# A change to a kernel

A Trainium2 kernel in raw Bass. Each change is traced through the code before it is run; then its result is given, and at the end why.

## The inputs

From the reference program:

~~~python
kernel_name = 'mk_gnn_resnorm_d4_gnn_r16_2a0c18'
~~~

The reference program's inputs, by name, type and shape:

~~~text
x: float32 [6250, 128]
src: int32 [100000]
dst: int32 [100000]
edge_attr_16: float32 [100000, 16]
edge_type_8: int32 [100000]
edge_weight: float32 [100000]
L0_gnn_W: float32 [128, 128]
L0_gnn_edge_w: float32 [16, 128]
L0_gnn_b: float32 [128]
L1_gnn_weight: float32 [8, 128, 128]
L1_gnn_bias: float32 [128]
L2_gnn_mlp_w1: float32 [256, 64]
L2_gnn_mlp_b1: float32 [64]
L2_gnn_mlp_w2: float32 [64, 1]
L2_gnn_mlp_b2: float32 [1]
L2_gnn_conv_w: float32 [128, 128]
L2_gnn_conv_b: float32 [128]
L3_gnn_W1: float32 [4, 128, 128]
L3_gnn_b1: float32 [4, 128]
L3_gnn_W2: float32 [4, 128, 128]
L3_gnn_b2: float32 [4, 128]
~~~

## The kernel

This version passes the check below. Parts that the changes do not touch are left out, as marked.

~~~python
from contextlib import ExitStack
import concourse.bass as bass
# ... lines 3 to 8 stand in the diff
P = 128
D = 128
HID = 64
EDIM = 16
RELS = 8
LAYERS = 4
# ... lines 15 to 20 stand in the diff
    E = src.shape[0]
    NG = -(-E // GE)
    NIT = NG // 2
    FULL = E // GE
    TAIL = E - FULL * GE
    TAILP = TAIL // TPG
    NB = -(-N // P)
    NPAD = NB * P
    CB = 7
    NCH = NB // CB
# ... lines 31 to 37 stand in the diff
        def sem(name):
# ... lines 39 to 60 stand in the diff
        srci = sb("srci", [P, NG * TPG + 2 * TPG], I32)
# ... lines 62 to 68 stand in the diff
        ews = sb("ews", [P, 2, TPG])
        stT = sb("stT", [P, CW])
        y = sb("y", [P, CW])
        sq = sb("sq", [P, CW])
        xn = sb("xn", [P, CW])
        xTs = sb("xTs", [P, CW])
        ident = sb("ident", [P, P])
        pcol = sb("pcol", [P, 1])
        stat = sb("stat", [P, 4, CB])
        dinv = sb("dinv", [P, NB])
        droot = sb("droot", [P, NB])
# ... lines 80 to 91 stand in the diff
        b0r = sb("b0r", [P, D])
        b1r = sb("b1r", [P, D])
# ... lines 94 to 97 left out
        l3b2r = sb("l3b2r", [P, D])
        l3b1c = sb("l3b1c", [P, 1])
# ... lines 100 to 105 stand in the diff
        ps4 = ctx.enter_context(nc.psum_tensor("ps4", [P, 2048], F32))
        s_load = sem("s_load")
        s_wload = sem("s_wload")
        s_xload = sem("s_xload")
        s_fill = sem("s_fill")
        s_iota = sem("s_iota")
        s_ident = sem("s_ident")
        s_chain = sem("s_chain")
        s_prep = sem("s_prep")
        s_plan = sem("s_plan")
# ... lines 116 to 121 stand in the diff
        r_oh = sem2("r_oh")
# ... lines 123 to 133 stand in the diff
        s_ew = sem2("s_ew")
        s_msg = sem2("s_msg")
        m_idx = sem2("m_idx")
        m_gath = sem2("m_gath")
# ... lines 138 to 153 left out
        d_sq = sem("d_sq")
        d_v = sem("d_v")
        d_out = sem("d_out")
        def phase(name, steps, kinds):
            p = {kind: sem(f"{name}_{kind}") for kind in kinds.split()}
            return {**p, "steps": steps, "centred": steps - 3, "varied": steps - 1}
        norm = "dv sq xn xs "
        N0 = phase("n0", 0, "xn t2 xT tb ev dma stored")
# ... lines 162 to 169 stand in the diff
        l_o = sem("l_o")
        l_acc = sem("l_acc")
        l_xo = sem("l_xo")
        l_dma = sem("l_dma")
        l_stored = sem("l_stored")
        def pass_waits(eng):
            eng.sem_inc(s_gate, 1)
        def as_row(v):
            return v.rearrange("(a n) -> a n", a=1)
        def window(base, w):
            if isinstance(w, int) and w == 0:
                return bass.ds(base, P)
            at = nc.s_assert_within(base + w * P, 0, MAXBASE, skip_runtime_bounds_check_because=
                                    "more than one window only from base 0")
            return bass.ds(at, P)
        def window_count(eng):
            return (eng.value_load(nwini[0:1, 0:1], min_val=1, max_val=NB),
# ... lines 187 to 192 stand in the diff
        def _(sp):
            sp.wait_ge(s_fill, 1)
            for r, a in ((RSRC, src), (RDST, dst), (RTYP, edge_type), (RWGT, edge_weight)):
# ... lines 196 to 201 stand in the diff
                sp.dma_start(EWb[j * EDIM:(j + 1) * EDIM, j, :], edge_w[:, :]).then_inc(s_wload, 16)
            loads = [(W0s[:, :], W0[:, :]), (W1s[:, :, :], W1r.rearrange("r i o -> i r o")),
# ... lines 204 to 208 left out
                     (mb2r[:, :], as_row(mlp_b2).broadcast_to([P, 1]))]
            for o, i in loads:
# ... lines 211 to 218 stand in the diff
                sp.dma_start(rows_of(xw_rows, c), blocks(msg[:, 0, 0:CW])).then_inc(N0["dma"], 16)
                sp.wait_ge(N0["dma"], 16 * c + 16)
                sp.sem_inc(N0["stored"], 1)
# ... lines 222 to 227 left out
            with sp.Fori(0, NIT - 1) as it:
                for b in range(2):
# ... lines 230 to 235 stand in the diff
                    if k % 2:
                        sp.wait_ge(N1["dmb"], 16 * (c * 3 + k // 2) + 16)
                        sp.sem_inc(N1["storedb"], 1)
                    else:
                        sp.wait_ge(N1["dma"], 16 * (c * 4 + k // 2) + 16)
                        sp.sem_inc(N1["stored"], 1)
                for k in range(CB):
                    ready, done, per = ((N1["ev"], N1["dma"], 4), (N1["eva"], N1["dmb"], 3))[k % 2]
                    sp.wait_ge(ready, c * per + k // 2 + 2)
                    pass_waits(sp)
                    sp.dma_start(ht[bass.ds(c * CB + k, 1)].rearrange("a p n -> (a p) n"), msg[:, k % 2, :]).then_inc(done, 16)
# ... lines 247 to 252 stand in the diff
                sp.dma_start(rows_of(a_rows, c), msg[:, 0, 0:CB * HID].rearrange("p (b f) -> p b f", f=HID)).then_inc(N2["dma"], 16)
                sp.wait_ge(N2["eva"], c + 1)
                pass_waits(sp)
# ... lines 256 to 258 left out
                sp.sem_inc(N2["stored"], 1)
            nwin, more = window_count(sp)
# ... lines 261 to 264 left out
            with sp.Fori(0, NIT) as it:
# ... lines 266 to 268 left out
                for b in range(2):
                    with sp.If(more > 0):
                        with sp.Fori(1, more + 1) as w:
# ... lines 272 to 308 stand in the diff
                    pool.wait_ge(idx_ready[b], it + 1)
                    pass_waits(pool)
                    for j in range(TPG):
                        pool.indirect_dma_start(G[:, b, j * width:(j + 1) * width], None, table[:, :],
                                                bass.IndirectOffsetOnAxis(ap=idx[:, b, j:j + 1], axis=0)
                                                ).then_inc(gathered[b], 16)
# ... lines 315 to 329 left out
            zero_acc(d_t, 1)
            pool.wait_ge(d_out, 16)
# ... lines 332 to 347 stand in the diff
                act.copy(idx[:, b, :], lists[:, bass.ds(it * (2 * TPG) + b * TPG, TPG)]).then_inc(idx_ready[b], 1)
            def index_round(R, lists, l=0):
# ... lines 350 to 355 stand in the diff
                act.wait_ge(p["dv"], c * p["steps"] + p["varied"])
                act.activation(stat[:, 2, :], stat[:, 1, :], ACT.Sqrt).then_inc(p["sq"], 1)
                act.wait_ge(p["xn"], c + 1)
# ... lines 359 to 377 left out
            with act.Fori(0, NCH) as c:
                stage_acc(N1, c)
                norm_steps(N1, c)
                transposed(N1, c)
                for k in range(1, CB, 2):
# ... lines 383 to 389 stand in the diff
                norm_steps(N2, c)
                transposed(N2, c)
                act.wait_ge(N2["tb"], c + 1)
# ... lines 393 to 404 left out
            with act.Fori(0, NIT) as it:
                for b in range(2):
                    turned_onehots(b, it * nwin)
                for b in range(2):
# ... lines 409 to 412 left out
                    act.activation(hid[:, b, :], G[:, b, 0:TPG * HID], ACT.Gelu).then_inc(m_gelu[b], 1)
                    stage_idx(b, it + 1, m_gelu, it, m_idx, srci)
                    act.wait_ge(m_dot[b], it * 2 + 2)
# ... lines 416 to 422 stand in the diff
                norm_steps(N3, c)
# ... lines 424 to 431 stand in the diff
                    act.wait_ge(l_o, l * NCH + c + 1)
# ... lines 433 to 438 stand in the diff
        def _(pe):
            pe.wait_ge(s_ident, 1)
            for r in range(4):
# ... lines 442 to 445 left out
                for j in range(TPG):
                    m = pe.transpose(ps4[:, j * P:j * P + NG], v[0:NG, j, :], ident[0:NG, 0:NG])
# ... lines 448 to 454 stand in the diff
            def turn_chunk(source, done):
                for k in range(CB):
# ... lines 457 to 465 left out
            def segment_sums(rows, b, q0):
                window_sums(rows, b, q0)
                with pe.If(more > 0):
                    with pe.Fori(1, more + 1) as w:
                        window_sums(rows, b, q0 + w)
# ... lines 471 to 479 stand in the diff
                pe.sem_inc(m_exp[b], 1)
            with pe.Fori(0, NCH) as c:
                pe.wait_ge(N0["xn"], c + 1)
# ... lines 483 to 489 left out
            with pe.Fori(0, NIT) as it:
# ... lines 491 to 498 left out
                                      EWb[:, 4 * h:4 * h + 4, :].rearrange("p j f -> p (j f)"), start=True, stop=True)
                    m.then_inc(s_ew[b], 1)
# ... lines 501 to 506 stand in the diff
                pe.wait_ge(N1["xn"], c + 1)
                turn_chunk(xn, N1["t2"])
                pe.wait_ge(N1["xT"], c + 1)
                for k in range(CB):
                    if k % 2:
                        pe.wait_ge(N1["eva"], c * 3 + k // 2 + 1)
                    else:
                        pe.wait_ge(N1["ev"], c * 4 + k // 2 + 1)
                    for h in range(2):
# ... lines 516 to 522 stand in the diff
                pe.wait_ge(N2["xn"], c + 1)
                turn_chunk(xn, N2["t2"])
                pe.wait_ge(N2["xT"], c + 1)
# ... lines 526 to 562 left out
            for b in range(2):
                pe.wait_ge(m_dacc[b], NIT * nwin + 1)
# ... lines 565 to 582 stand in the diff
                        m = pe.matmul(psA[:, lo:hi], WA[:, :], acc[:, bass.ds(c * CW + lo, hi - lo)], start=True, stop=True)
                    m.then_inc(l_h, 1)
# ... lines 585 to 593 left out
        def _(dve):
            chain = [0]
            def link(ins):
                chain[0] += 1
                ins.then_inc(s_chain, 1)
                dve.wait_ge(s_chain, chain[0])
            for r in range(4):
                if r == RDST:
# ... lines 602 to 607 stand in the diff
            dve.memset(one11[:, :], 1.0)
            dve.memset(onec[:, :], 1.0)
            dve.memset(X[:, (NB - 1) * P:NPAD], 0.0).then_inc(s_fill, 1)
            for b in range(2):
                dve.sem_inc(r_acc[b], 1)
# ... lines 613 to 623 stand in the diff
            dve.sem_inc(s_prep, 1)
            link(dve.tensor_copy(raw[RTYP], raw[RTYP].bitcast(I32)))
# ... lines 626 to 632 left out
            lists = ((RSRC, srci), (RDST, dstf), (RTYP, reli), (RWGT, wedge))
            for r, to in lists:
# ... lines 635 to 637 left out
                dve.sem_inc(s_pe, 1)
            dve.wait_ge(s_pt, 5)
# ... lines 640 to 645 stand in the diff
            link(dve.tensor_copy(basei[:, :], base))
# ... lines 647 to 650 left out
            nwin, more = window_count(dve)
# ... lines 652 to 677 left out
            def add_sums(b, base, w, q, q0):
                last_add(r_acc, b, w, q, q0)
# ... lines 680 to 691 stand in the diff
                        if messages:
                            dve.wait_ge(R.gathered[b], it * (16 * TPG) + 16 * TPG)
                            dve.wait_ge(s_ew[b], it + 1)
                            dve.tensor_tensor(msg[:, b, :], G[:, b, :], ps4[:, b * GE:(b + 1) * GE], ALU.mult).then_inc(s_msg[b], 1)
                        add_sums(b, bases[b], 0, q, q)
                        with dve.If(more > 0):
                            with dve.Fori(1, more + 1) as w:
                                make_onehots(b, bases[b], w, it, qw + w, weights)
                                add_sums(b, bases[b], w, q + w, q)
            def spread(ap):
                return ap.unsqueeze(1).broadcast_to([P, CB, D])
# ... lines 703 to 726 left out
                dve.tensor_tensor(blocks(xn[:, :]), y3, per_node(stat[:, 3, :]), ALU.mult).then_inc(p["xn"], 1)
            def chunk(table, c):
                return table[:, bass.ds(c * CW, CW)]
            dve.wait_ge(s_xload, 32)
            with dve.Fori(0, NCH) as c:
                dve.tensor_copy(xn[:, :], chunk(X, c)).then_inc(N0["xn"], 1)
                dve.wait_ge(N0["tb"], c + 1)
                dve.wait_ge(N0["stored"], c + 1)
                dve.tensor_copy(msg[:, 0, 0:CW], ps4[:, 0:CW]).then_inc(N0["ev"], 1)
# ... lines 736 to 741 stand in the diff
                step(dve.tensor_tensor(y[:, :], psA[:, 0:CW], chunk(X, c), ALU.add))
                step(dve.tensor_tensor(blocks(y[:, :]), blocks(y[:, :]), spread(b0r[:, :]), ALU.add))
                normalise(N1, c, step, k)
                for k in range(0, CB, 2):
                    dve.wait_ge(N1["tb"], c * CB + k + 1)
# ... lines 747 to 753 stand in the diff
                step(dve.tensor_tensor(blocks(y[:, :]), blocks(psA[:, 0:CW]), spread(b1r[:, :]), ALU.add))
# ... lines 755 to 766 left out
            def add_degrees(b, base, w, q, q0, first):
                last_add(m_dacc, b, 0 if first else w, q, q0)
                dve.wait_ge(m_deg[b], q + 1)
                at = acc[0:1, window(base, w)]
# ... lines 771 to 802 left out
            dve.tensor_tensor(blocks(XT2[:, :]), blocks(XT2[:, :]), dinv[:, :].unsqueeze(2).broadcast_to([P, NB, D]),
# ... lines 804 to 811 stand in the diff
                step(dve.tensor_tensor(y[:, :], psA[:, 0:CW], chunk(XT2, c), ALU.add))
                step(dve.tensor_tensor(blocks(y[:, :]), blocks(y[:, :]), per_node(dinv[:, bass.ds(c * CB, CB)]), ALU.mult))
# ... lines 814 to 834 stand in the diff
                normalise(NF, c, step, k)
                dve.wait_ge(NF["xn"], c + 1)
                pass_waits(dve)
# ... lines 838 to 852 left out
    for i, (shape, dtype) in enumerate(_OUTS):
# ... lines 854 to 859 left out
~~~

## The check

Each version is built for the chip and then run in the instruction-level simulator with its race detector on. The run must end, and the outputs must be finite and agree with the reference within bounds. A version can fail by a data race, a semaphore race, a deadlock, NaN or inf, wrong values, a read of memory that it has not written, or a refusal by the build. The simulator fills memory that was never written with NaN and refuses most reads of bytes that still belong to an earlier tile.

## Change 1, to the kernel above

~~~diff
--- before.py
+++ after.py
@@ -3,6 +3,8 @@
 from concourse import mybir
 F32 = mybir.dt.float32
 I32 = mybir.dt.int32
+F16 = mybir.dt.float16
+BF16 = mybir.dt.bfloat16
 ALU = mybir.AluOpType
 ACT = mybir.ActivationFunctionType
 AXX = mybir.AxisListType.X
@@ -15,6 +17,11 @@
 TPG = 8
 GE = TPG * P
 EPS = 1e-5
+TB = 32
+KS = 4
+BT = 5
+BE = BT * P
+EXACT = 256
 def gnn_program(nc, x, src, dst, edge_attr, edge_type, edge_weight, W0, edge_w, b0, W1r, bias1,
                 mlp_w1, mlp_b1, mlp_w2, mlp_b2, conv_w, conv_b, L3W1, L3b1, L3W2, L3b2, out):
     N = x.shape[0]
@@ -31,7 +38,16 @@
     CW = CB * P
     LASTROWS = N - (NB - 1) * P
     MAXBASE = NPAD - P
+    NT = NPAD // TB
+    SG = -(-NB // KS)
+    BN = SG * TB
+    TS = KS * BN
+    NCB = 14
+    CC = NCB * TB
+    NCI = NT // (2 * NCB)
+    PADDED = NG * GE - E
     assert NG == 2 * NIT and NG == FULL + 1 and TAIL % TPG == 0 and NB == CB * NCH
+    assert NT == 4 * NIT and NT == 2 * NCB * NCI and TAIL > EXACT and E >= BE
     with ExitStack() as ctx:
         def sb(name, shape, dt=F32):
             return ctx.enter_context(nc.sbuf_tensor(name, shape, dt))
@@ -39,22 +55,44 @@
             return ctx.enter_context(nc.semaphore(name))
         def sem2(name):
             return [sem(f"{name}{b}") for b in range(2)]
-        def scratch(name, shape):
-            return nc.dram_tensor(name, shape, F32, kind="Internal").ap()
+        def scratch(name, shape, dt=F32):
+            return nc.dram_tensor(name, shape, dt, kind="Internal").ap()
         xw_rows = scratch("xw_rows", (NPAD, D))
         ht_rows = scratch("ht_rows", (NPAD * RELS, D))
         a_rows = scratch("a_rows", (NPAD, HID))
         b_rows = scratch("b_rows", (NPAD, HID))
         xt_rows = scratch("xt_rows", (NPAD, D))
         x_rows = scratch("x_rows", (NPAD, D))
-        iota = sb("iota", [P, NPAD])
-        X = sb("X", [P, NPAD])
-        XT2 = sb("XT2", [P, NPAD])
+        x_keep = scratch("x_keep", (NPAD, D))
+        key_rows = scratch("key_rows", (E, 3))
+        A_rows = scratch("A_rows", (NT, P, TS), BF16)
+        big = sb("big", [P, 3 * NPAD + 6 * GE])
+        iota = big[:, 0:NPAD]
+        XT2 = big[:, NPAD:2 * NPAD]
+        X = big[:, 2 * NPAD:3 * NPAD]
+        G, onehot, msg = (big[:, 3 * NPAD + k * 2 * GE:3 * NPAD + (k + 1) * 2 * GE].rearrange("p (b n) -> p b n", b=2)
+                          for k in range(3))
+        Aring = big[:, 0:NCB * TS].bitcast(BF16).rearrange("p (r m t n) -> p r m t n", r=2, m=NCB, n=TB)
         acc = sb("acc", [P, NPAD])
-        G = sb("G", [P, 2, GE])
-        onehot = sb("onehot", [P, 2, GE])
-        msg = sb("msg", [P, 2, GE])
-        hid = sb("hid", [P, 2, TPG * HID])
+        xsb = sb("xsb", [P, NB * 3 * D // 2])
+        xs = xsb[:, :].bitcast(BF16).rearrange("p (t k f) -> p t k f", k=3, f=D)
+        taken = [0]
+        def part(words):
+            taken[0] += words
+            return xsb[:, taken[0] - words:taken[0]]
+        ohS = part(BT * KS * P).bitcast(BF16).rearrange("p (u n) -> p u n", u=2)
+        ohB = part(BT * BN).bitcast(BF16).rearrange("p (u n) -> p u n", u=2)
+        Astage = part(TS).bitcast(BF16).rearrange("p (u s k n) -> p u s k n", u=2, s=SG, k=KS)
+        hid = part(2 * TPG * HID).rearrange("p (b n) -> p b n", b=2)
+        EWb = part(TPG * D).rearrange("p (j f) -> p j f", j=TPG)
+        W1s = part(RELS * D).rearrange("p (r f) -> p r f", r=RELS)
+        iotaS = sb("iotaS", [P, KS * P], F16)
+        iotaB = sb("iotaB", [P, BN], F16)
+        keys = sb("keys", [P, 2, BT, 3])
+        kk = sb("kk", [P, 2, BT])
+        starts = sb("starts", [1, 2, NT + 4])
+        starti = sb("starti", [1, NT + 4], I32)
+        densei = sb("densei", [1, 1], I32)
         attr = sb("attr", [P, 2, TPG * EDIM])
         attrT = sb("attrT", [P, 2, P])
         bwin = sb("bwin", [P, 2, HID])
@@ -62,7 +100,7 @@
         reli = sb("reli", [P, NG * TPG], I32)
         dstf = sb("dstf", [P, NG * TPG])
         wedge = sb("wedge", [P, NG * TPG])
-        ewt = sb("ewt", [P, NG * TPG])
+        ewt = wedge
         idx = sb("idx", [P, 2, TPG], I32)
         zed = sb("zed", [P, 2, TPG])
         tanhz = sb("tanhz", [P, 2, TPG])
@@ -80,12 +118,11 @@
         onec = sb("onec", [P, 1])
         small = sb("small", [P, 8])
         rowf = sb("rowf", [1, 4, NG])
+        badrow = sb("badrow", [1, 4])
         basei = sb("basei", [1, NG], I32)
         nwini = sb("nwini", [1, 2], I32)
         one11 = sb("one11", [1, 1])
         W0s = sb("W0s", [P, D])
-        EWb = sb("EWb", [P, TPG, D])
-        W1s = sb("W1s", [P, RELS, D])
         W2s = sb("W2s", [P, 2 * HID + D])
         WA = sb("WA", [P, D])
         WB = sb("WB", [P, D])
@@ -100,6 +137,11 @@
         l3b2c = sb("l3b2c", [P, 1])
         raw = [XT2[:, k * GE:(k + 1) * GE] for k in range(4)]
         RSRC, RDST, RTYP, RWGT = range(4)
+        atmost = XT2[:, 4 * GE:5 * GE]
+        counts = XT2[:, 5 * GE:5 * GE + NT]
+        keyraw = acc[:, 0:3 * GE].rearrange("p (e k) -> p e k", k=3)
+        next1 = acc[:, 3 * GE:4 * GE]
+        nextx = acc[:, 4 * GE:5 * GE]
         xchunks = X[:, :].rearrange("p (b f) -> p b f", f=D)
         psS = [ctx.enter_context(nc.psum_tensor(f"psS{b}", [P, 512], F32)) for b in range(2)]
         psA = ctx.enter_context(nc.psum_tensor("psA", [P, 1024], F32))
@@ -116,6 +158,22 @@
         s_pt = sem("s_pt")
         s_pe = sem("s_pe")
         s_zero = sem("s_zero")
+        c_keys = sem("c_keys")
+        c_list = sem("c_list")
+        c_ge = sem("c_ge")
+        c_cnt = sem("c_cnt")
+        c_start = sem("c_start")
+        b_keys = sem2("b_keys")
+        b_kk = sem("b_kk")
+        b_oh = sem2("b_oh")
+        b_bank = sem("b_bank")
+        b_ev = sem("b_ev")
+        b_dma = sem2("b_dma")
+        b_free = sem2("b_free")
+        a_ready = sem2("a_ready")
+        a_done = sem2("a_done")
+        a_add = sem2("a_add")
+        x_s = sem("x_s")
         s_gate = sem("s_gate")
         r_idx = sem2("r_idx")
         r_ohraw = sem2("r_ohraw")
@@ -123,11 +181,14 @@
         r_seg = sem2("r_seg")
         r_acc = sem2("r_acc")
         class Round:
-            def __init__(self, name, number, weighted=0):
+            def __init__(self, number, weighted, gathered, first):
                 self.g0 = number * NIT
                 self.w0 = weighted * NIT
-                self.gathered = sem2(name + "_gath")
-        R0, R1, R2b, R3 = Round("r0", 0), Round("r1", 1, 0), Round("r2b", 2, 1), Round("r3", 3)
+                self.gathered = gathered
+                self.d0 = first * NIT
+        r_gath = sem2("r_gath")
+        l_gath = sem2("l_gath")
+        R0, R1, R2b, R3 = Round(0, 0, r_gath, 0), Round(1, 0, r_gath, 1), Round(2, 1, r_gath, 2), Round(3, 0, l_gath, 0)
         s_attr = sem2("s_attr")
         s_attrp = sem2("s_attrp")
         s_attrT = sem2("s_attrT")
@@ -162,8 +223,7 @@
         N1 = phase("n1", 8, norm + "st t1 t2 xT tb ev eva dma dmb stored storedb")
         N2 = phase("n2", 8, norm + "st t1 t2 xT tb ev eva eva2 dma dmb stored")
         N3 = phase("n3", 10, norm + "st t1 t2 eva dma stored")
-        NF = phase("nf", 7, norm + "dma dmb")
-        l_x2 = sem("l_x2")
+        NF = phase("nf", 7, norm + "dma")
         l_w = sem("l_w")
         l_h = sem("l_h")
         l_relu = sem("l_relu")
@@ -187,6 +247,10 @@
                     eng.value_load(nwini[0:1, 1:2], min_val=0, max_val=NB - 1))
         def blocks(ap):
             return ap.rearrange("p (b f) -> p b f", f=D)
+        def dense_flag(eng):
+            return eng.value_load(densei[0:1, 0:1], min_val=0, max_val=1)
+        R1N, R2N = 0, NIT
+        NSTEP = 2 * NIT
         ALLW = 16 * (TPG + 11)
         block = ctx.enter_context(nc.Block())
         @block.sync
@@ -196,6 +260,9 @@
                 v = raw[r] if r == RWGT else raw[r].bitcast(I32)
                 sp.dma_start(v[0:FULL, :], a[0:FULL * GE].rearrange("(g e) -> g e", e=GE)).then_inc(s_load, 16)
                 sp.dma_start(v[FULL:FULL + 1, 0:TAIL], as_row(a[FULL * GE:E])).then_inc(s_load, 16)
+            for v, shift in ((next1.bitcast(I32), 1), (nextx.bitcast(I32), EXACT)):
+                sp.dma_start(v[0:FULL, :], dst[shift:FULL * GE + shift].rearrange("(g e) -> g e", e=GE)).then_inc(s_load, 16)
+                sp.dma_start(v[FULL:FULL + 1, 0:TAIL - shift], as_row(dst[FULL * GE + shift:E])).then_inc(s_load, 16)
             sp.dma_start(blocks(X[:, 0:(NB - 1) * P]), x[0:(NB - 1) * P, :].rearrange("(b p) f -> p b f", p=P)).then_inc(s_xload, 16)
             sp.dma_start(X[0:LASTROWS, (NB - 1) * P:NPAD], x[(NB - 1) * P:N, :]).then_inc(s_xload, 16)
             for j in range(TPG):
@@ -211,8 +278,11 @@
                 sp.dma_start(o, i).then_inc(s_wload, 16)
             def rows_of(table, c):
                 return table.rearrange("(b p) f -> p b f", p=P)[:, bass.ds(c * CB, CB), :]
-            for s in (N0["stored"], N1["stored"], N1["storedb"], N2["stored"], N3["stored"], l_stored):
+            for s in (N0["stored"], N1["stored"], N1["storedb"], N2["stored"], N3["stored"], l_stored, *b_free):
                 sp.sem_inc(s, 1)
+            sp.wait_ge(c_keys, 1)
+            sp.dma_start(key_rows[0:FULL * GE, :].rearrange("(g e) k -> g (e k)", e=GE), acc[0:FULL, 0:3 * GE]).then_inc(c_list, 16)
+            sp.dma_start(key_rows[FULL * GE:E, :].rearrange("(a e) k -> a (e k)", a=1), acc[FULL:FULL + 1, 0:3 * TAIL]).then_inc(c_list, 16)
             with sp.Fori(0, NCH) as c:
                 sp.wait_ge(N0["ev"], c + 2)
                 pass_waits(sp)
@@ -230,6 +300,23 @@
                     load_attr(b, it, it * 2 + b, P)
             load_attr(0, NIT - 1, NG - 2, P)
             load_attr(1, NIT - 1, NG - 1, TAILP)
+            def load_keys(u, m):
+                start = sp.value_load(starti[0:1, bass.ds(m, 1)], min_val=0, max_val=E - BE)
+                sp.dma_start(keys[:, u, :, :], key_rows[bass.ds(start, BE), :].rearrange("(p j) k -> p j k", j=BT)
+                             ).then_inc(b_keys[u], 16)
+            def block_traffic(n0):
+                with sp.Fori(0, NIT) as it:
+                    n = it + n0
+                    for u in range(2):
+                        sp.wait_ge(b_oh[u], n + 2)
+                        pass_waits(sp)
+                        load_keys(u, n * 2 + 2 + u)
+                    for u in range(2):
+                        sp.wait_ge(b_dma[u], n * 16 + 16)
+                        sp.sem_inc(b_free[u], 1)
+            sp.wait_ge(c_start, 1)
+            for u in range(2):
+                load_keys(u, u)
             ht = ht_rows.rearrange("(b p r) f -> b p (r f)", p=P, r=RELS)
             with sp.Fori(0, NCH) as c:
                 def stored(k):
@@ -247,6 +334,7 @@
                     if k:
                         stored(k - 1)
                 stored(CB - 1)
+            block_traffic(R1N)
             with sp.Fori(0, NCH) as c:
                 sp.wait_ge(N2["ev"], c + 2)
                 pass_waits(sp)
@@ -272,37 +360,43 @@
                             load_window(b, bases[b], w, it * nwin + w)
             sp.wait_ge(d_v, 2)
             sp.dma_start(xt_rows.rearrange("(b p) f -> p b f", p=P), blocks(XT2[:, :])).then_inc(d_out, 16)
+            block_traffic(R2N)
             with sp.Fori(0, NCH) as c:
                 sp.wait_ge(N3["xn"], c + 1)
                 pass_waits(sp)
-                sp.dma_start(rows_of(x_rows, c), blocks(xn[:, :])).then_inc(N3["dma"], 16)
-                sp.wait_ge(N3["dma"], 16 * c + 16)
+                for table in (x_rows, x_keep):
+                    sp.dma_start(rows_of(table, c), blocks(xn[:, :])).then_inc(N3["dma"], 16)
+                sp.wait_ge(N3["dma"], 32 * c + 32)
                 sp.sem_inc(N3["stored"], 1)
-            with sp.Fori(0, LAYERS) as l:
-                sp.dma_start(WA[:, :], L3W1[bass.ds(l, 1)].rearrange("a i o -> (a i) o")).then_inc(l_w, 16)
-                sp.dma_start(WB[:, :], L3W2[bass.ds(l, 1)].rearrange("a i o -> (a i) o")).then_inc(l_w, 16)
-                sp.dma_start(l3b2r[:, :], L3b2[bass.ds(l, 1), :].broadcast_to([P, D])).then_inc(l_w, 16)
-                sp.dma_start(l3b1c[:, :], L3b1[bass.ds(l, 1), :].rearrange("a f -> f a")).then_inc(l_w, 16)
-                sp.dma_start(l3b2c[:, :], L3b2[bass.ds(l, 1), :].rearrange("a f -> f a")).then_inc(l_w, 16)
-                with sp.Fori(0, NCH) as c:
-                    sp.wait_ge(l_xo, l * NCH + c + 1)
-                    pass_waits(sp)
-                    sp.dma_start(rows_of(x_rows, c), blocks(y[:, :])).then_inc(l_dma, 16)
-                    sp.wait_ge(l_dma, (l * NCH + c) * 16 + 16)
-                    sp.sem_inc(l_stored, 1)
-                sp.wait_ge(l_acc, l * NCH + NCH)
-                pass_waits(sp)
+            sp.wait_ge(N3["xs"], NCH)
+            for u in range(2):
+                sp.wait_ge(b_dma[u], 16 * NSTEP)
+            dense = dense_flag(sp)
+            with sp.If(dense > 0):
+                with sp.Fori(0, LAYERS) as l:
+                    with sp.Fori(0, NCI) as i:
+                        for r in range(2):
+                            sp.wait_ge(a_done[r], l * NCI + i + 1)
+                            pass_waits(sp)
+                            for h in range(2):
+                                half = NCB // 2
+                                sp.dma_start(Aring[:, r, h * half:(h + 1) * half, :, :].rearrange("p m t n -> p m (t n)"),
+                                             A_rows[bass.ds(i * (2 * NCB) + r * NCB + h * half, half), :, :].rearrange("m p c -> p m c")
+                                             ).then_inc(a_ready[r], 16)
+            sp.wait_ge(l_stored, LAYERS * NCH + 1)
+            sp.dma_start(blocks(X[:, :]), x_keep.rearrange("(b p) f -> p b f", p=P)).then_inc(s_xload, 16)
+            sp.dma_start(blocks(XT2[:, :]), x_rows.rearrange("(b p) f -> p b f", p=P)).then_inc(s_xload, 16)
             sp.wait_ge(NF["xs"], NCH)
             sp.dma_start(out[0:(NB - 1) * P, :].rearrange("(b p) f -> p b f", p=P), blocks(X[:, 0:(NB - 1) * P])).then_inc(NF["dma"], 16)
-            sp.dma_start(out[(NB - 1) * P:N, :], X[0:LASTROWS, (NB - 1) * P:NPAD]).then_inc(NF["dmb"], 16)
-            sp.wait_ge(NF["dma"], 16)
-            sp.wait_ge(NF["dmb"], 16)
+            sp.dma_start(out[(NB - 1) * P:N, :], X[0:LASTROWS, (NB - 1) * P:NPAD]).then_inc(NF["dma"], 16)
+            sp.wait_ge(NF["dma"], 32)
         @block.gpsimd
         def _(pool):
             pool.iota(iota[:, :], [[1, NPAD]], base=0, channel_multiplier=0,
                       allow_small_or_imprecise_dtypes=True).then_inc(s_iota, 1)
             pool.iota(pcol[:, :], [[0, 1]], base=0, channel_multiplier=1,
                       allow_small_or_imprecise_dtypes=True).then_inc(s_iota, 1)
+            pool.wait_ge(c_list, 32)
             pool.memset(acc[:, :], 0.0).then_inc(s_zero, 1)
             def gathers(it, idx_ready, gathered, table, width):
                 for b in range(2):
@@ -332,16 +426,24 @@
             with pool.Fori(0, NIT) as it:
                 gathers(it + R2b.g0, r_idx, R2b.gathered, xt_rows, D)
             pool.wait_ge(N3["stored"], NCH + 1)
+            dense = dense_flag(pool)
             with pool.Fori(0, LAYERS) as l:
-                with pool.Fori(0, NIT) as it:
-                    gathers(l * NIT + it + R3.g0, r_idx, R3.gathered, x_rows, D)
-                pool.wait_ge(l_stored, l * NCH + NCH + 1)
-                pass_waits(pool)
+                with pool.If(dense < 1):
+                    with pool.Fori(0, NIT) as it:
+                        gathers(l * NIT + it + R3.g0, r_idx, R3.gathered, x_rows, D)
+                with pool.Fori(0, NCH) as c:
+                    pool.wait_ge(l_xo, l * NCH + c + 1)
+                    pass_waits(pool)
+                    pool.dma_start(x_rows.rearrange("(b p) f -> p b f", p=P)[:, bass.ds(c * CB, CB), :],
+                                   blocks(y[:, :])).then_inc(l_dma, 16)
+                    pool.wait_ge(l_dma, (l * NCH + c) * 16 + 16)
+                    pool.sem_inc(l_stored, 1)
         @block.scalar
         def _(act):
             act.wait_ge(s_plan, 1)
             nwin, more = window_count(act)
             act.sem_inc(N1["eva"], 1)
+            act.sem_inc(b_ev, KS)
             def stage_idx(b, it, free, count, idx_ready, lists):
                 act.wait_ge(free[b], count + 1)
                 pass_waits(act)
@@ -350,6 +452,25 @@
                 with act.Fori(0, NIT) as it:
                     for b in range(2):
                         stage_idx(b, it, r_seg, (l * NIT + it + R.g0) * nwin, r_idx, lists)
+            def block_stage(u, n):
+                m = n * 2 + u
+                act.wait_ge(b_free[u], n + 1)
+                for k in range(KS):
+                    act.wait_ge(b_bank, m * KS + 2 * KS + k + 1)
+                    act.copy(Astage[:, u, :, k, :], ps4[:, k * 512:k * 512 + BN].rearrange("p (s n) -> p s n", n=TB)).then_inc(b_ev, 1)
+                act.wait_ge(b_ev, m * KS + 2 * KS)
+                pass_waits(act)
+                act.dma_start(A_rows[bass.ds(m, 1), :, :].rearrange("a p c -> (a p) c"),
+                              Astage[:, u, :, :, :].rearrange("p s k n -> p (s k n)")).then_inc(b_dma[u], 16)
+            def index_and_stage_round(R, lists, n0):
+                for b in range(2):
+                    stage_idx(b, 0, r_seg, R.g0 * nwin, r_idx, lists)
+                with act.Fori(0, NIT - 1) as it:
+                    for b in range(2):
+                        block_stage(b, it + n0)
+                        stage_idx(b, it + 1, r_seg, (it + 1 + R.g0) * nwin, r_idx, lists)
+                for b in range(2):
+                    block_stage(b, NIT - 1 + n0)
             def norm_steps(p, c):
                 act.wait_ge(p["dv"], c * p["steps"] + p["centred"])
                 act.activation(sq[:, :], y[:, :], ACT.Square).then_inc(p["sq"], 1)
@@ -383,7 +504,7 @@
                     act.wait_ge(N1["tb"], c * CB + k + 1)
                     act.wait_ge(N1["storedb"], c * 3 + k // 2 + 1)
                     act.copy(msg[:, 1, :], ps4[:, 1024:2048]).then_inc(N1["eva"], 1)
-            index_round(R1, reli)
+            index_and_stage_round(R1, reli, R1N)
             summed(R1)
             with act.Fori(0, NCH) as c:
                 stage_acc(N2, c)
@@ -416,7 +537,7 @@
                     act.activation(tanhz[:, b, :], zed[:, b, :], ACT.Tanh, bias=mb2r[:, :], scale=0.5).then_inc(m_tanh[b], 1)
             act.wait_ge(d_t, 1)
             act.activation(droot[:, :], ps4[:, 0:NB], ACT.Sqrt, bias=onec[:, :]).then_inc(d_sq, 1)
-            index_round(R2b, srci)
+            index_and_stage_round(R2b, srci, R2N)
             summed(R2b)
             with act.Fori(0, NCH) as c:
                 stage_acc(N3, c)
@@ -424,8 +545,15 @@
                 act.wait_ge(N3["t2"], c + 1)
                 pass_waits(act)
                 act.copy(acc[:, bass.ds(c * CW, CW)], psA[:, 0:CW]).then_inc(N3["eva"], 1)
+            dense = dense_flag(act)
             with act.Fori(0, LAYERS) as l:
-                index_round(R3, srci, l)
+                act.dma_start(WA[:, :], L3W1[bass.ds(l, 1)].rearrange("a i o -> (a i) o")).then_inc(l_w, 16)
+                act.dma_start(WB[:, :], L3W2[bass.ds(l, 1)].rearrange("a i o -> (a i) o")).then_inc(l_w, 16)
+                act.dma_start(l3b2r[:, :], L3b2[bass.ds(l, 1), :].broadcast_to([P, D])).then_inc(l_w, 16)
+                act.dma_start(l3b1c[:, :], L3b1[bass.ds(l, 1), :].rearrange("a f -> f a")).then_inc(l_w, 16)
+                act.dma_start(l3b2c[:, :], L3b2[bass.ds(l, 1), :].rearrange("a f -> f a")).then_inc(l_w, 16)
+                with act.If(dense < 1):
+                    index_round(R3, srci, l)
                 with act.Fori(0, NCH) as c:
                     act.wait_ge(l_h, l * NCH + c + 1)
                     act.activation(xTs[:, :], psA[:, 0:CW], ACT.Relu, bias=l3b1c[:, :]).then_inc(l_relu, 1)
@@ -433,6 +561,10 @@
                     pass_waits(act)
                     act.activation(acc[:, bass.ds(c * CW, CW)], ps4[:, 1024:1024 + CW], ACT.Identity,
                                    bias=l3b2c[:, :]).then_inc(l_acc, 1)
+                act.wait_ge(l_acc, l * NCH + NCH)
+                act.wait_ge(l_xo, l * NCH + NCH)
+                pass_waits(act)
+            act.wait_ge(s_xload, 64)
             with act.Fori(0, NCH) as c:
                 norm_steps(NF, c)
         @block.tensor
@@ -448,7 +580,8 @@
                 m.then_inc(s_pt, 1)
             pe.wait_ge(s_prep, 5)
             pe.transpose(psA[0:1, 0:NG], small[0:NG, 0:1], ident[0:NG, 0:NG])
-            pe.transpose(psA[0:1, P:P + NG], small[0:NG, 1:2], ident[0:NG, 0:NG]).then_inc(s_pt, 1)
+            pe.transpose(psA[0:1, P:P + NG], small[0:NG, 1:2], ident[0:NG, 0:NG])
+            pe.transpose(psA[0:1, 2 * P:2 * P + NG], small[0:NG, 2:3], ident[0:NG, 0:NG]).then_inc(s_pt, 1)
             pe.wait_ge(s_plan, 1)
             nwin, more = window_count(pe)
             pe.wait_ge(s_wload, ALLW)
@@ -471,9 +604,26 @@
             def plain_round(R, l=0):
                 with pe.Fori(0, NIT) as it:
                     for b in range(2):
-                        pe.wait_ge(R.gathered[b], (l * NIT + it) * (16 * TPG) + 16 * TPG)
+                        pe.wait_ge(R.gathered[b], (l * NIT + it + R.d0) * (16 * TPG) + 16 * TPG)
                         segment_sums(G, b, (l * NIT + it + R.g0) * nwin)
+            def block_counts(u, n):
+                m = n * 2 + u
+                pe.wait_ge(b_oh[u], n + 2)
+                for k in range(KS):
+                    pe.wait_ge(b_ev, m * KS + k + 1)
+                    for j in range(BT):
+                        mm = pe.matmul(ps4[:, k * 512:k * 512 + BN], ohS[:, u, (j * KS + k) * P:(j * KS + k + 1) * P],
+                                       ohB[:, u, j * BN:(j + 1) * BN], start=(j == 0), stop=(j == BT - 1))
+                    mm.then_inc(b_bank, 1)
+            def counting_round(R, n0):
+                with pe.Fori(0, NIT) as it:
+                    for b in range(2):
+                        block_counts(b, it + n0)
+                        pe.wait_ge(R.gathered[b], (it + R.d0) * (16 * TPG) + 16 * TPG)
+                        segment_sums(G, b, (it + R.g0) * nwin)
+            pe.sem_inc(b_bank, 2 * KS)
             for b in range(2):
+                pe.sem_inc(a_done[b], 1)
                 pe.sem_inc(r_seg[b], 1)
                 pe.sem_inc(s_attrp[b], 1)
                 pe.sem_inc(m_tp[b], 1)
@@ -501,6 +651,9 @@
                 for b in range(2):
                     pe.wait_ge(s_msg[b], it + 2)
                     segment_sums(msg, b, it * nwin)
+            pe.wait_ge(c_cnt, NT + 1)
+            pe.wait_ge(r_acc[0], NIT * nwin + 1)
+            pe.matmul(psS[0][0:1, 0:NT], onec[0:NG, :], counts[0:NG, :], start=True, stop=True).then_inc(s_pt, 1)
             with pe.Fori(0, NCH) as c:
                 pe.wait_ge(N1["st"], c + 1)
                 turn_chunk(stT, N1["t1"])
@@ -516,7 +669,11 @@
                         m = pe.matmul(ps4[:, (k % 2) * 1024 + h * 512:(k % 2) * 1024 + (h + 1) * 512], xTs[:, k * P:(k + 1) * P],
                                       W1s[:, 4 * h:4 * h + 4, :].rearrange("p r f -> p (r f)"), start=True, stop=True)
                     m.then_inc(N1["tb"], 1)
-            plain_round(R1)
+            pe.wait_ge(N1["ev"], NCH * 4 + 1)
+            pe.wait_ge(N1["eva"], NCH * 3 + 1)
+            pe.wait_ge(c_start, 1)
+            counting_round(R1, R1N)
+            pe.wait_ge(b_ev, 2 * NIT * KS + KS)
             with pe.Fori(0, NCH) as c:
                 pe.wait_ge(N2["st"], c + 1)
                 turn_chunk(stT, N2["t1"])
@@ -565,18 +722,38 @@
             for k in range(NB):
                 m = pe.matmul(ps4[:, k:k + 1], acc[0:1, k * P:(k + 1) * P], one11[:, :], start=True, stop=True)
             m.then_inc(d_t, 1)
-            plain_round(R2b)
+            pe.wait_ge(d_sq, 1)
+            counting_round(R2b, R2N)
             with pe.Fori(0, NCH) as c:
                 pe.wait_ge(N3["st"], c + 1)
                 turn_chunk(stT, N3["t1"])
                 pe.wait_ge(N3["xn"], c + 1)
                 turn_chunk(xn, N3["t2"])
             pe.wait_ge(N3["eva"], NCH)
+            pe.wait_ge(b_ev, 4 * NIT * KS + KS)
+            dense = dense_flag(pe)
             with pe.Fori(0, LAYERS) as l:
-                plain_round(R3, l)
+                with pe.If(dense < 1):
+                    plain_round(R3, l)
+                    for b in range(2):
+                        pe.wait_ge(r_acc[b], (l * NIT + NIT + R3.g0) * nwin + 1)
+                    pass_waits(pe)
+                with pe.If(dense > 0):
+                    pe.wait_ge(x_s, l * (4 * NCH) + 4 * NCH)
+                    pass_waits(pe)
+                    with pe.Fori(0, NCI) as i:
+                        for r in range(2):
+                            pe.wait_ge(a_ready[r], (l * NCI + i) * 32 + 32)
+                            pe.wait_ge(a_add[r], l * NCI + i + 1)
+                            for t in range(NB):
+                                for k in range(3):
+                                    m = pe.matmul(psS[r][:, 0:CC], xs[:, t, k, :], Aring[:, r, :, t, :],
+                                                  start=(t == 0 and k == 0), stop=(t == NB - 1 and k == 2))
+                            m.then_inc(a_done[r], 1)
+                    for r in range(2):
+                        pe.wait_ge(a_add[r], l * NCI + NCI + 1)
+                    pass_waits(pe)
                 pe.wait_ge(l_w, l * 80 + 80)
-                for b in range(2):
-                    pe.wait_ge(r_acc[b], (l * NIT + NIT + R3.g0) * nwin + 1)
                 pass_waits(pe)
                 with pe.Fori(0, NCH) as c:
                     for lo, hi in ((0, 512), (512, CW)):
@@ -602,6 +779,10 @@
                     dve.memset(raw[r].bitcast(I32), -1)
                 else:
                     dve.memset(raw[r], 0.0)
+            for v in (next1, nextx):
+                dve.memset(v.bitcast(I32), 2 * NPAD)
+            dve.memset(starts[:, :, :], 0.0)
+            dve.memset(starti[:, :], 0)
             dve.memset(EWb[:, :, :], 0.0)
             dve.memset(attr[:, :, :], 0.0)
             dve.memset(srci[:, NG * TPG:], 0)
@@ -613,11 +794,32 @@
                 dve.sem_inc(s_msg[b], 1)
                 dve.sem_inc(m_h[b], 1)
                 dve.sem_inc(m_dacc[b], 1)
+                dve.sem_inc(b_oh[b], 1)
+                dve.sem_inc(a_add[b], 1)
+            dve.sem_inc(c_cnt, 1)
             for p in (N0, N1, N2):
                 dve.sem_inc(p["ev"], 1)
             dve.wait_ge(s_iota, 2)
             dve.tensor_scalar(ident[:, :], iota[:, 0:P], pcol[:, 0:1], None, ALU.is_equal).then_inc(s_ident, 1)
-            dve.wait_ge(s_load, 16 * 8)
+            dve.tensor_copy(iotaS[:, :], iota[:, 0:KS * P])
+            dve.tensor_copy(iotaB[:, :], iota[:, 1:BN + 1])
+            dve.wait_ge(s_load, 16 * 12)
+            srcn, dstn = raw[RSRC].bitcast(I32), raw[RDST].bitcast(I32)
+            ka, kb = G[:, 0, :].bitcast(I32), G[:, 1, :].bitcast(I32)
+            shift_s, shift_t = (KS * P).bit_length() - 1, TB.bit_length() - 1
+            link(dve.tensor_scalar(ka, srcn, KS * P - 1, None, ALU.bitwise_and))
+            link(dve.tensor_copy(keyraw[:, :, 0], ka))
+            link(dve.tensor_scalar(ka, srcn, shift_s - shift_t, 15 * TB, ALU.logical_shift_right, ALU.bitwise_and))
+            link(dve.tensor_scalar(kb, dstn, TB - 1, None, ALU.bitwise_and))
+            link(dve.scalar_tensor_tensor(keyraw[:, :, 1], ka, 1.0, kb, ALU.add, ALU.add))
+            link(dve.tensor_scalar(ka, dstn, shift_t, None, ALU.logical_shift_right))
+            link(dve.tensor_copy(keyraw[:, :, 2], ka))
+            dve.sem_inc(c_keys, 1)
+            unsorted, many = G[:, 0, :], G[:, 1, :]
+            link(dve.tensor_tensor(unsorted, dstn, next1.bitcast(I32), ALU.is_gt))
+            link(dve.tensor_tensor(many, dstn, nextx.bitcast(I32), ALU.is_equal))
+            link(dve.tensor_tensor(many, many, unsorted, ALU.max))
+            link(dve.tensor_reduce(small[:, 2:3], many, AXX, ALU.max))
             link(dve.tensor_copy(raw[RSRC], raw[RSRC].bitcast(I32)))
             dve.sem_inc(s_prep, 1)
             link(dve.tensor_copy(raw[RDST], raw[RDST].bitcast(I32)))
@@ -640,6 +842,7 @@
             lo, hi, span, base = (rowf[:, k, :] for k in range(4))
             link(dve.tensor_copy(lo, psA[0:1, 0:NG]))
             link(dve.tensor_tensor(span, psA[0:1, P:P + NG], lo, ALU.subtract))
+            link(dve.tensor_reduce(badrow[:, 0:1], psA[0:1, 2 * P:2 * P + NG], AXX, ALU.max))
             link(dve.tensor_reduce(hi[:, 0:1], span, AXX, ALU.max))
             link(dve.tensor_scalar(hi[:, 1:2], hi[:, 0:1], float(P), None, ALU.is_lt))
             link(dve.tensor_scalar(base, lo, float(MAXBASE), hi[:, 1:2], ALU.min, ALU.mult))
@@ -680,12 +883,35 @@
                 dve.wait_ge(r_seg[b], q + 2)
                 at = acc[:, window(base, w)]
                 dve.tensor_tensor(at, at, psS[b][:, 0:P], ALU.add).then_inc(r_acc[b], 1)
-            def round_(R, weights, l=0, messages=False):
+            def block_onehots(u, n):
+                dve.wait_ge(b_keys[u], n * 16 + 16)
+                dve.scalar_tensor_tensor(kk[:, u, :], keys[:, u, :, 2], iota[:, bass.ds(n * 2 + u, 1)], keys[:, u, :, 1],
+                                         ALU.is_equal, ALU.mult).then_inc(b_kk, 1)
+                dve.wait_ge(b_bank, n * (2 * KS) + (u + 1) * KS)
+                for j in range(BT):
+                    dve.tensor_scalar(ohS[:, u, j * KS * P:(j + 1) * KS * P], iotaS[:, :], keys[:, u, j, 0:1], None, ALU.is_equal)
+                dve.wait_ge(b_kk, n * 2 + u + 1)
+                for j in range(BT):
+                    last = dve.tensor_scalar(ohB[:, u, j * BN:(j + 1) * BN], iotaB[:, :], kk[:, u, j:j + 1], None, ALU.is_equal)
+                last.then_inc(b_oh[u], 1)
+            def count_edges(it):
+                for k in range(4):
+                    m = it * 4 + k
+                    dve.wait_ge(c_cnt, m + 1)
+                    dve.tensor_tensor(atmost, iota[:, bass.ds(m * TB + (TB - 1), 1)].broadcast_to([P, GE]), raw[RDST],
+                                      ALU.is_ge).then_inc(c_ge, 1)
+                    dve.wait_ge(c_ge, m + 1)
+                    dve.tensor_reduce(counts[:, bass.ds(m, 1)], atmost, AXX, ALU.add).then_inc(c_cnt, 1)
+            def round_(R, weights, l=0, messages=False, n0=None):
                 with dve.Fori(0, NIT) as it:
                     bases = []
                     q = (l * NIT + it + R.g0) * nwin
                     qw = (it + R.w0) * nwin
+                    if messages:
+                        count_edges(it)
                     for b in range(2):
+                        if n0 is not None:
+                            block_onehots(b, it + n0)
                         bases.append(load_base(it, b))
                         make_onehots(b, bases[b], 0, it, qw, weights)
                     for b in range(2):
@@ -736,6 +962,18 @@
             dve.wait_ge(N0["stored"], NCH + 1)
             dve.wait_ge(s_zero, 1)
             round_(R0, None, messages=True)
+            dve.wait_ge(s_pt, 6)
+            first, size = starts[:, 0, :], starts[:, 1, :]
+            link(dve.tensor_scalar(first[:, 1:NT + 1], psS[0][0:1, 0:NT], -float(PADDED), None, ALU.add))
+            link(dve.tensor_tensor(size[:, 0:NT], first[:, 1:NT + 1], first[:, 0:NT], ALU.subtract))
+            link(dve.tensor_reduce(badrow[:, 1:2], size[:, 0:NT], AXX, ALU.max))
+            link(dve.tensor_scalar(badrow[:, 1:2], badrow[:, 1:2], float(BE), None, ALU.is_gt))
+            link(dve.tensor_tensor(badrow[:, 0:1], badrow[:, 0:1], badrow[:, 1:2], ALU.max))
+            link(dve.tensor_scalar(badrow[:, 0:1], badrow[:, 0:1], 0.0, None, ALU.is_equal))
+            link(dve.tensor_copy(densei[:, :], badrow[:, 0:1]))
+            link(dve.tensor_scalar(first[:, 0:NT], first[:, 0:NT], float(E - BE), None, ALU.min))
+            link(dve.tensor_copy(starti[:, 0:NT], first[:, 0:NT]))
+            dve.sem_inc(c_start, 1)
             with dve.Fori(0, NCH) as c:
                 step, k = stepper(N1, c)
                 dve.wait_ge(N1["t1"], c + 1)
@@ -747,7 +985,7 @@
                     dve.wait_ge(N1["stored"], c * 4 + k // 2 + 1)
                     dve.tensor_copy(msg[:, 0, :], ps4[:, 0:1024]).then_inc(N1["ev"], 1)
             dve.wait_ge(s_zero, 2)
-            round_(R1, wedge)
+            round_(R1, wedge, n0=R1N)
             with dve.Fori(0, NCH) as c:
                 step, k = stepper(N2, c)
                 dve.wait_ge(N2["t1"], c + 1)
@@ -804,8 +1042,19 @@
                               ALU.mult).then_inc(d_v, 1)
             dve.wait_ge(m_ewt, NG)
             dve.wait_ge(s_zero, 4)
-            round_(R2b, ewt)
+            round_(R2b, ewt, n0=R2N)
+            def split(v, c, count):
+                hi, mid, lo = (xs[:, bass.ds(c * CB, CB), k, :] for k in range(3))
+                rest = blocks(sq[:, :])
+                for s, ins in enumerate((lambda: dve.tensor_copy(hi, v),
+                                         lambda: dve.tensor_tensor(rest, v, hi, ALU.subtract),
+                                         lambda: dve.tensor_copy(mid, rest),
+                                         lambda: dve.tensor_tensor(lo, rest, mid, ALU.subtract))):
+                    ins().then_inc(x_s, 1)
+                    dve.wait_ge(x_s, count * 4 + s + 1)
             dve.wait_ge(d_v, 2)
+            for u in range(2):
+                dve.wait_ge(b_free[u], NSTEP + 1)
             with dve.Fori(0, NCH) as c:
                 step, k = stepper(N3, c)
                 dve.wait_ge(N3["t1"], c + 1)
@@ -814,21 +1063,32 @@
                 step(dve.tensor_tensor(blocks(y[:, :]), blocks(y[:, :]), spread(cbr[:, :]), ALU.add))
                 step(dve.tensor_tensor(y[:, :], y[:, :], chunk(X, c), ALU.add))
                 normalise(N3, c, step, k)
+                dve.wait_ge(N3["xn"], c + 1)
+                split(blocks(xn[:, :]), c, c)
             dve.wait_ge(N3["eva"], NCH)
+            dense = dense_flag(dve)
             with dve.Fori(0, LAYERS) as l:
-                round_(R3, None, l=l)
+                with dve.If(dense < 1):
+                    round_(R3, None, l=l)
+                with dve.If(dense > 0):
+                    with dve.Fori(0, NCI) as i:
+                        for r in range(2):
+                            dve.wait_ge(a_done[r], l * NCI + i + 2)
+                            at = acc[:, bass.ds(i * (2 * CC) + r * CC, CC)]
+                            dve.tensor_tensor(at, at, psS[r][:, 0:CC], ALU.add).then_inc(a_add[r], 1)
                 dve.wait_ge(l_w, l * 80 + 80)
                 pass_waits(dve)
                 with dve.Fori(0, NCH) as c:
-                    dve.wait_ge(l_o, l * NCH + c + 1)
-                    new = blocks(ps4[:, 0:CW])
-                    dve.tensor_tensor(blocks(chunk(XT2, c)), new, spread(l3b2r[:, :]), ALU.add).then_inc(l_x2, 1)
-                    dve.wait_ge(l_stored, l * NCH + c + 1)
-                    dve.tensor_tensor(blocks(y[:, :]), new, spread(l3b2r[:, :]), ALU.add).then_inc(l_xo, 1)
+                    lc = l * NCH + c
+                    dve.wait_ge(l_o, lc + 1)
+                    dve.wait_ge(l_stored, lc + 1)
+                    dve.tensor_tensor(blocks(y[:, :]), blocks(ps4[:, 0:CW]), spread(l3b2r[:, :]), ALU.add).then_inc(l_xo, 1)
+                    dve.wait_ge(l_xo, lc + 1)
+                    split(blocks(y[:, :]), c, lc + NCH)
                 dve.wait_ge(l_acc, l * NCH + NCH)
                 pass_waits(dve)
-            dve.wait_ge(l_x2, LAYERS * NCH)
             dve.wait_ge(l_stored, LAYERS * NCH + 1)
+            dve.wait_ge(s_xload, 64)
             with dve.Fori(0, NCH) as c:
                 step, k = stepper(NF, c)
                 step(dve.tensor_tensor(y[:, :], chunk(XT2, c), chunk(X, c), ALU.add))
~~~

### Trace

1. The hunks in order.
- Constants and asserts: `TB`, `KS`, `BT`, `BE`, `EXACT`, `NT`, `SG`, `BN`, `TS`, `NCB`.
- SBUF: `iota`, `XT2`, `X`, `G`, `onehot`, `msg` and `Aring` are views of `big`. `hid`, `EWb`, `W1s`, `ohS`, `ohB`, `Astage` are views of `xsb`, which `xs` also covers. `ewt = wedge`. New `keys`, `kk`, `starts`, `starti`, `densei`, `badrow`.
- More views: `atmost`, `counts` in `XT2`; `keyraw`, `next1`, `nextx` in `acc`.
- Semaphores `c_*`, `b_*`, `a_*`, `x_s`; shared `r_gath`, own `l_gath`; `l_x2` and `NF["dmb"]` go.
- SP: shifted `dst` loads, the `key_rows` store, block traffic, `x_keep`, the `Aring` ring, final reloads of `X` and `XT2`.
- Pool: a wait on `c_list`, sparse gathers under a flag, the `x_rows` stores.
- Act: `Astage` copies from `ps4`, `A_rows` stores, layer weight loads.
- PE: a third transpose, the `counts` matmul, block matmuls in `ps4`, dense matmuls in `psS`.
- DVE: keys, flags, counts, starts, one-hots, `split`, dense adds.

2. Sizes. `NT == 4 * NIT` gives NIT = NB, and NB = 7·NCH = 7·NCI. The `part` calls need 2560 + 5·BN + TS + 3072 words against 192·NB. NB = 42 needs 8800 against 8064; NB = 49 needs 2560 + 2080 + 1664 + 3072 = 9376 against 9408. NB = 49 is therefore the smallest fit. It gives NG = 98, NPAD = 6272, NT = 196, BN = 416, TS = 1664. `Aring` takes 14·1664 = 23296 of 24960 words in `big`. `counts` ends at 5120 + 196 = 5316, inside `XT2`; `nextx` ends at 5120, inside `acc`. The shapes fit.

3. SBUF total at NB = 49. `big` 99840, `acc` 25088, `xsb` 37632: 162560 bytes. `iotaS`, `iotaB`, `keys`, `kk`, `starts`, `starti`, `densei` add 4420: 166980. `attr`, `attrT`, `bwin` 2560, index lists 3200 + 3·3136 = 12608: 182148. The five CW tiles add 17920: 200068. `ident`, `stat`, `dinv`, `droot` about 1016, `W0s`, `W2s`, `WA`, `WB` 2560, `rowf` and `basei` 1960, three printed bias rows 1536: about 207140 against about 208 KiB. A few declarations are left out, so the total cannot be finished; the printed ones fit.

4. Start of the kernel. DVE fills `next1` and `nextx` with 2·NPAD before `s_fill`; SP waits `s_fill` and loads them, raising `s_load` to 16·(8 + 4). DVE waits `16 * 12`: matches. DVE then writes `keyraw` in `acc[:, 0:3072]` under `link` and runs `dve.sem_inc(c_keys, 1)`. SP waits `c_keys`, stores two pieces, `c_list` reaches 32.

5. Who may touch `acc` next? Pool runs `pool.wait_ge(c_list, 32)` and then `pool.memset(acc[:, :], 0.0)`, all 6272 columns. The store's reads of `acc[.., 0:3072]` are covered by that wait. `next1` is `acc[:, 3072:4096]` and `nextx` is `acc[:, 4096:5120]`. Their readers are `dve.tensor_tensor(unsorted, dstn, next1.bitcast(I32), ALU.is_gt)` and the `is_equal` with `nextx`. Both stand after `dve.sem_inc(c_keys, 1)`.

6. Is there another edge from those reads to the memset? The Pool block up to it holds two `iota` instructions, the `c_list` wait and the memset, with nothing left out between. `c_list` is raised only by SP's two DMAs, which depend on `c_keys` and on nothing DVE does later. `link` increments `s_chain`, which only DVE awaits in the printed code. The Trainium skill's architecture page says engines are independent processors, synchronised only by semaphores. So a 4-byte write over all of `next1` and `nextx` is unordered with DVE's reads. In time the store is over a megabyte and the reads are two instructions, so values would probably survive; the ordering is still missing. This stays open as a race.

7. Key arithmetic. `src & 511` is k·128 + p; `(src >> 4) & 480` is s·32; adding 1 and `dst & 31` gives a key matched by `iotaB` = 1..416. All are exact in F16. A mismatched block gives `kk` = 0, which matches nothing. `Astage` order (s k n) makes t = 4s + k = src >> 7, the tile `xs[:, t, k, :]` expects. Consistent.

8. Counts. Four columns per trip over 49 trips give `c_cnt` = 197, and PE waits `NT + 1`. Padded destinations of −1 are counted in every column and `PADDED` is subtracted; whether left-out lines alter `raw[RDST]` in place is not printed. `psS[0]` is guarded by `r_acc[0]`, and PE's next use follows `c_start`.

9. Block pipeline. For m = 0, DVE needs `b_bank` ≥ 4, initial 8; for general m it needs 4m + 4, the value once block m−2 is done. PE waits `b_ev` ≥ 4m + k + 1 with 4 initially; Act waits `b_bank` ≥ 4m + 8 + k + 1. `load_keys` last reads entry 197 of the 200 in `starti`. `b_free` ends at 99 = `NSTEP + 1`. Before R2b, `pe.wait_ge(d_sq, 1)` protects `ps4`. Closed.

10. Dense layers. `a_ready` rises 32 a trip, `a_done` starts at 1, DVE waits i + 2, PE waits `a_add` i + 1. `x_s` reaches 28(l + 1) before layer l. `split` in layer l follows all `a_done` of that layer, so PE has finished reading `xs`. SP's first ring write follows `N3["xs"]` and `b_dma`. Closed on printed lines.

11. Layer weights and `l_stored`. Act reloads after `l_acc` and `l_xo` of the previous layer, which imply PE and DVE reads are done. SP's initial `l_stored` increment precedes Pool's through `N3["stored"]`. The final reload waits for 29 (LAYERS·NCH + 1). Closed.

12. Weighing. Counts and layouts agree where printed. The fault is step 6: `c_keys` releases `acc` before DVE has read `next1` and `nextx`, and Pool's memset covers them. It is present on every schedule as a missing order and sits at the very start of the kernel, ahead of any other risk. A race report on `acc` between Pool's memset and DVE's comparison is the forecast. What remains uncertain is whether the detector reports a pair that is far apart in time.

Verdict before the run: it fails with a data race (chance of passing: 13 in 100).

### Result

The version failed with a data race.

~~~text
RaceCondition: Single-core race (core 0)
WRITE(acc) without proper synchronization with prior op READ(acc) which is DVE instruction #25, but this WRITE is only synchronized with DVE instructions through #24.
Prior Instruction I-3317 : DVE TensorTensor out=[dt.float32@big_set+18816:[[24960, 128], [1, 1024]]] in=[dt.int32@big_set+7296:[[24960, 128], [1, 1024]], dt.int32@acc_set+3072:[[6272, 128], [1, 1024]]] op=AluOpType.is_gt  update:S[s_chain]++1
Current Instruction I-715 :  PL Memset wait:S[c_list]>=32 out=[dt.float32@acc_set:[[6272, 128], [1, 6272]]] mode=Const constant=0  update:S[s_zero]++1
~~~

## Trying a fix

Steps 5 and 6 found it: DVE instruction #25 is the `is_gt` that reads `next1`, `acc` column 3072 onward. Pool's memset, gated by `s_c_list` through `c_list` 32, is ordered only through #24. The `nextx` read after #25 has the same gap, so `c_keys` must follow both reads.

~~~diff
--- before.py
+++ after.py
@@ -815,8 +815,8 @@
             link(dve.tensor_scalar(ka, dstn, shift_t, None, ALU.logical_shift_right))
             link(dve.tensor_copy(keyraw[:, :, 2], ka))
-            dve.sem_inc(c_keys, 1)
             unsorted, many = G[:, 0, :], G[:, 1, :]
             link(dve.tensor_tensor(unsorted, dstn, next1.bitcast(I32), ALU.is_gt))
             link(dve.tensor_tensor(many, dstn, nextx.bitcast(I32), ALU.is_equal))
+            dve.sem_inc(c_keys, 1)
             link(dve.tensor_tensor(many, many, unsorted, ALU.max))
             link(dve.tensor_reduce(small[:, 2:3], many, AXX, ALU.max))
~~~

Each `link` waits for its comparison before DVE raises `c_keys`, so SP's stores, `c_list` and the memset now follow both reads. The count stays 1 and neither comparison needs anything from SP or Pool, so no cycle or space is added. The remaining risk is a later fault in the large change, in the block pipeline, the shared views or left-out lines, which this early report hid. Chance of passing: 66 in 100.

The patched version passed the check.

The pass bears out the moved increment: both comparisons now complete before SP can store and Pool can clear `acc`. This cures the fault and gives up only the overlap of the stores with those comparisons; the patched version was not run on a chip. Two slips: "gated by `s_c_list`" names no semaphore, the wait is on `c_list`; and "neither comparison needs anything from SP" overlooks SP's loads, already awaited by `dve.wait_ge(s_load, 16 * 12)`.

## Why change 1 failed

The rule is that engines are ordered only by semaphores, which is on the Trainium skill's architecture page. Before the change DVE kept no temporaries in `acc` at this point, and its later users could wait for `s_zero`, so the memset needed no wait. The missing edge is real on a chip. Harm is unclear: a zeroed `next1` would give `dst > 0`, hence `densei` 0 and the gather path, while a zeroed `nextx` alone could miss a run of equal destinations longer than `EXACT`.

The trace in hindsight. Steps 5 and 6 decided it, and both hold. The report settles the doubt in step 12 whether the detector would name accesses that may lie far apart in time. Its strides also confirm NB = 49 from step 2. Step 3 could not finish its total and step 8 left `raw[RDST]` open, both because of left-out lines; the pass of the patched version settles the first, and the second only if its run took the dense path, which is not shown. Step 6 judged that values would probably survive, which no run shows.

To carry over. When several temporaries share a buffer that another engine later clears, list each engine's last reads and writes of each column range and check that the clear is ordered after them all, including accesses that the signalling engine issues after its increment.
